# A change to a kernel

A Trainium2 kernel in Tile for eight cores. Each change is traced through the code before it is run; then its result is given, and at the end why.

## The inputs

From the reference program:

~~~python
kernel_name = 'mk_seq_preln_d1_jaxref_r8_7f64cf'
_drawn_inputs = setup_float32
def setup_float32(seed: int=0):
    np.random.seed(seed)
    _w = jnp.asarray
    def _L0_attn_setup():
        import jax, jax.numpy as jnp
        import numpy as np
        B, S, D, H = (2, 256, 256, 16)
        HD = D // H
        def _alibi_slopes(num_heads):
            ratio = 2.0 ** (-8.0 / num_heads)
            return ratio ** jnp.arange(1, num_heads + 1, dtype=jnp.float32)
        key = jax.random.key(0)
        ks = jax.random.split(key, 9)
        sd = 1.0 / np.sqrt(D)
        inp = {'x': jax.random.normal(ks[0], (B, S, D), dtype=jnp.float32)}
        for i, name in enumerate(['Wq', 'Wk', 'Wv', 'Wo']):
            inp[name] = jax.random.normal(ks[1 + i], (D, D), dtype=jnp.float32) * sd
        for i, name in enumerate(['bq', 'bk', 'bv', 'bo']):
            inp[name] = jax.random.normal(ks[5 + i], (D,), dtype=jnp.float32) * 0.02
        return inp
    _L0_attn_in = _L0_attn_setup()
    def _L0_ffn_setup():
        import jax, jax.numpy as jnp
        import numpy as np
        EPS = 1e-08
        def _quantize(w):
            gamma = jnp.mean(jnp.abs(w))
            return jnp.clip(jnp.round(w / (gamma + EPS)), -1.0, 1.0)
        def _bitlinear(x, w):
            return jnp.matmul(x, _quantize(w).T)
        key = jax.random.key(0)
        k1, k2, k3, k4 = jax.random.split(key, 4)
        d, h = (256, 704)
        x = jax.random.normal(k1, (4, 256, d), dtype=jnp.float32)
        w1 = jax.random.normal(k2, (h, d), dtype=jnp.float32)
        w2 = jax.random.normal(k3, (h, d), dtype=jnp.float32)
        w3 = jax.random.normal(k4, (d, h), dtype=jnp.float32)
        return {'x': x, 'w1': w1, 'w2': w2, 'w3': w3}
    _L0_ffn_in = _L0_ffn_setup()
    _d = {'L0_attn_x': _L0_attn_in['x'], 'L0_attn_Wq': _L0_attn_in['Wq'], 'L0_attn_bq': _L0_attn_in['bq'], 'L0_attn_Wk': _L0_attn_in['Wk'], 'L0_attn_bk': _L0_attn_in['bk'], 'L0_attn_Wv': _L0_attn_in['Wv'], 'L0_attn_bv': _L0_attn_in['bv'], 'L0_attn_Wo': _L0_attn_in['Wo'], 'L0_attn_bo': _L0_attn_in['bo'], 'L0_ffn_w1': _L0_ffn_in['w1'], 'L0_ffn_w2': _L0_ffn_in['w2'], 'L0_ffn_w3': _L0_ffn_in['w3']}
    _x0 = _d['L0_attn_x']
    _d['L0_attn_x'] = jax.random.normal(jax.random.fold_in(jax.random.key(0), 1), (1, 2048, 256), dtype=_x0.dtype)
    del _x0
    return _d
def setup_float32(seed=0):
    import zlib
    import numpy as np
    out = dict(_drawn_inputs(seed))
    spreads = {}
    factors = {'L0_attn_bq': 6.572, 'L0_attn_bk': 8.0}
    for name, (base, spread) in spreads.items():
        noise = np.random.default_rng([zlib.crc32(name.encode()), seed]).standard_normal(out[name].shape)
        drawn = base * np.exp(spread * noise) if base else spread * noise
        out[name] = jnp.asarray(drawn.astype(out[name].dtype))
    for name, factor in factors.items():
        out[name] = (out[name] * factor).astype(out[name].dtype)
    return out
def setup_inputs():
    return {k: jnp.asarray(v).astype(jnp.bfloat16) for k, v in setup_float32(0).items()}
~~~

## The kernel

This version passes the check below.

~~~python
import contextlib
import numpy as np
import ml_dtypes
import concourse.bass as bass
from concourse import mybir
BF = mybir.dt.bfloat16
F32 = mybir.dt.float32
I32 = mybir.dt.int32
ALU = mybir.AluOpType
ACTF = mybir.ActivationFunctionType
AX = mybir.AxisListType
S, D, H, HD = 2048, 256, 16, 16
NCH, CH = 4, 512
FF = 704
GROUPS = [list(range(8))]
def input_shard_spec():
    return {}
def _split_bf16(v, n):
    out = []
    r = np.asarray(v, np.float64)
    for _ in range(n):
        a = r.astype(ml_dtypes.bfloat16)
        out.append(a)
        r = r - a.astype(np.float64)
    return out
def _tables():
    j = np.arange(S)
    ka = np.zeros((2, 2, 32, S), ml_dtypes.bfloat16)
    qa = np.zeros((8, 2, 2, 32, S), ml_dtypes.bfloat16)
    for e in (16, 17):
        ka[:, :, e] = 128 * (j // 128)
        ka[:, :, e + 2] = j % 128
    ka[:, :, 20:23] = 1.0
    for c in range(8):
        for h in range(2):
            s = np.float32(2.0 ** (-8.0 / H)) ** np.float32(2 * c + h + 1)
            shi, slo = _split_bf16(s, 2)
            su = float(shi) + float(slo)
            qa[c, :, h, 16] = qa[c, :, h, 18] = shi
            qa[c, :, h, 17] = qa[c, :, h, 19] = slo
            for k, part in enumerate(_split_bf16(-su * j, 3)):
                qa[c, :, h, 20 + k] = part
    ident = np.eye(128, dtype=np.float32)
    p = np.arange(128)
    tri = np.where(p[:, None] > p[None, :], -1e30, 0.0)
    cst = np.concatenate([ident, tri], 1).astype(ml_dtypes.bfloat16)
    return ka.reshape(128, S), qa.reshape(8, 128, S), cst
def kernel(tc, ins, outs):
    nc = tc.nc
    x = ins["L0_attn_x"][0]
    out = outs[0][0]
    ka_np, qa_np, cst_np = _tables()
    ka_d = nc.inline_tensor(ka_np, name="t_ka")
    qa_d = nc.inline_tensor(qa_np, name="t_qa")
    cst_d = nc.inline_tensor(cst_np, name="t_cst")
    pid = nc.partition_id()
    def own(ap):
        return ap[bass.ds(pid, 1)].squeeze(0)
    with contextlib.ExitStack() as st:
        con = st.enter_context(tc.tile_pool(name="con", bufs=1))
        wk = st.enter_context(tc.tile_pool(name="wk", bufs=2))
        pP = st.enter_context(tc.tile_pool(name="pP", bufs=5))
        psc = st.enter_context(tc.psum_pool(name="psc", bufs=3))
        pctx = st.enter_context(tc.psum_pool(name="pctx", bufs=1))
        pm = st.enter_context(tc.psum_pool(name="pm", bufs=1))
        def ct(shape, dt, name):
            return con.tile(shape, dt, name=name)
        xg = [ct([128, 2, 512], BF, f"xg{c}") for c in range(2)]
        xg2 = ct([128, 2, 2, 512], BF, "xg2")
        gsum = ct([1, 8, 4], F32, "gsum")
        w12g = ct([128, 8, 2, 2, 88], BF, "w12g")
        w3g = ct([128, 8, 6, 32], BF, "w3g")
        cA = ct([128, 2, 128], BF, "cA")
        cB = [ct([128, 2, 64], BF, f"cB{c}") for c in range(2)]
        oA = ct([128, 8, D], BF, "oA")
        oB = [ct([64, 8, D], BF, f"oB{c}") for c in range(2)]
        shared = [t[:] for t in [xg[1], xg2, gsum, w12g, w3g, cA, oA] + cB + oB]
        st.enter_context(tc.manual_schedule())
        cc = st.enter_context(tc.collective(replica_groups=GROUPS, sems=11, shared_outs=shared))
        sem = dict(zip(("x1", "x2", "ws", "w", "c0", "c1", "c2", "c3", "oA", "oB0", "oB1"), cc.sems))
        nc.scalar.preload_act_table_set("natural_log_exp_and_others")
        xo = [ct([128, D], BF, f"xo{a}") for a in range(2)]
        xown = own(x.rearrange("(c s p) d -> s c p d", s=8, p=64))
        def load_x(a):
            nc.sync.dma_start(out=xo[a][0:64], in_=xown[2 * a])
            nc.scalar.dma_start(out=xo[a][64:128], in_=xown[2 * a + 1])
        xl = ct([128, 4, D], BF, "xl")
        nc.sync.dma_start(out=xl[:], in_=x[0:CH].rearrange("(t p) d -> p t d", p=128))
        load_x(0)
        wst = ct([128, 3, 2, 32], BF, "wst")
        wsrc = [own(ins[n].rearrange("(k p) (s e) -> s p k e", p=128, s=8)) for n in ("L0_attn_Wq", "L0_attn_Wk", "L0_attn_Wv")]
        cst = ct([128, 256], BF, "cst")
        ident = cst[:, 0:128]
        tri = cst[:, 128:256]
        bst = ct([1, 2, 32], BF, "bst")
        ka = [ct([128, CH], BF, f"ka{c}") for c in range(NCH)]
        qa = [ct([128, CH], BF, f"qa{c}") for c in range(NCH)]
        qsrc = own(qa_d)
        def load_aug(c):
            nc.sync.dma_start(out=ka[c][:], in_=ka_d[:, c * CH:(c + 1) * CH])
            nc.sync.dma_start(out=qa[c][:], in_=qsrc[:, c * CH:(c + 1) * CH])
        w12s = ct([128, 2, D], BF, "w12s")
        w3s = ct([32, FF], BF, "w3s")
        nc.scalar.dma_start(out=cst[:], in_=cst_d[:, :])
        nc.sync.dma_start(out=wst[:, 1], in_=wsrc[1])
        nc.sync.dma_start(out=wst[:, 0], in_=wsrc[0])
        for q, n in enumerate(("L0_attn_bq", "L0_attn_bk")):
            nc.sync.dma_start(out=bst[:, q], in_=own(ins[n].rearrange("(s o e) -> s o e", s=8, o=1)))
        load_aug(0)
        nc.sync.dma_start(out=wst[:, 2], in_=wsrc[2])
        for i, n in enumerate(("L0_ffn_w1", "L0_ffn_w2")):
            nc.sync.dma_start(out=w12s[0:88, i], in_=own(ins[n].rearrange("(s p) d -> s p d", s=8)))
        nc.sync.dma_start(out=w3s[:], in_=own(ins["L0_ffn_w3"].rearrange("(s p) f -> s p f", s=8)))
        load_aug(1)
        load_x(1)
        load_aug(2)
        wo = ct([128, 2, D], BF, "wo")
        for h in range(2):
            nc.sync.dma_start(out=wo[:, h], in_=ins["L0_attn_Wo"].rearrange("(r h e) d -> h r e d", r=8, h=2)[h])
        load_aug(3)
        bvt = ct([128, 2], BF, "bvt")
        for h in range(2):
            nc.sync.dma_start(out=bvt[:, h:h + 1], in_=ins["L0_attn_bv"].rearrange("(r h e o) -> h r e o", r=8, h=2, o=1)[h])
        bo = ct([1, D], BF, "bo")
        nc.sync.dma_start(out=bo[:], in_=ins["L0_attn_bo"].rearrange("(o d) -> o d", o=1))
        xB = ct([64, 2, D], BF, "xB")
        for c2 in range(2):
            nc.sync.dma_start(out=xB[:, c2], in_=xown[2 + c2])
        eps = ct([128, 1], F32, "eps")
        nc.gpsimd.memset(eps[:], 1e-5)
        wqk = ct([128, 2, 2, 2, 2, 32], BF, "wqk")
        nc.gpsimd.memset(wqk[:], 0.0)
        brow = ct([1, 2, 2, 2, 32], BF, "brow")
        nc.gpsimd.memset(brow[:], 0.0)
        vaug = [ct([128, 4, 2, 17], BF, f"vaug{c}") for c in range(NCH)]
        for c in range(NCH):
            nc.gpsimd.memset(vaug[c][:], 1.0)
        ones = ct([128, 128], BF, "ones")
        nc.gpsimd.memset(ones[:], 1.0)
        onesf = ct([128, 128], F32, "onesf")
        nc.gpsimd.memset(onesf[:], 1.0)
        wab = ct([128, 4], F32, "wab")
        nc.gpsimd.memset(wab[:], 0.0)
        for q in (1, 0):
            for r in range(2):
                nc.gpsimd.tensor_scalar(out=wqk[:, q, :, r, :, 0:16], in0=wst[:, q].rearrange("p k (h e) -> p k h e", h=2), scalar1=0.25 if q == 0 else 1.0, scalar2=None, op0=ALU.mult)
        for q in (1, 0):
            for r in range(2):
                nc.gpsimd.tensor_copy(out=brow[:, q, r, :, 0:16], in_=bst[:, q].rearrange("p (h e) -> p h e", h=2))
        QT = [ct([128, CH], BF, f"QT{c}") for c in range(NCH)]
        KT = [ct([128, CH], BF, f"KT{c}") for c in range(NCH)]
        bqk = ct([128, 2], F32, "bqk")
        xnTo = [ct([128, 2, 2, 64], BF, f"xnTo{a}") for a in range(2)]
        xnt = [ct([128, D], BF, f"xn{a}") for a in range(2)]
        stt = ct([128, 6, 6], F32, "stt")
        mv = ct([128, 6, 2], F32, "mv")
        rs = ct([128, 6, 2], F32, "rs")
        xnl = ct([128, 4, D], BF, "xnl")
        nmr = ct([128, 2], F32, "nmr")
        def stats(i, src):
            nc.vector.bn_stats(out=stt[:, i], in_=src)
            nc.vector.bn_aggr(out=mv[:, i], in_=stt[:, i])
        def rstd(a, b):
            nc.scalar.activation(rs[:, a:b, 0], mv[:, a:b, 1], ACTF.Ln, bias=eps[:])
            nc.scalar.activation(rs[:, a:b, 1], rs[:, a:b, 0], ACTF.Exp, scale=-0.5)
        def apply(eng, i, src, dst):
            eng.tensor_scalar(out=dst, in0=src, scalar1=mv[:, i, 0:1], scalar2=rs[:, i, 1:2], op0=ALU.subtract, op1=ALU.mult)
        def ln_first():
            stats(0, xl[:, 0])
            stats(4, xo[0][:])
            for t in range(1, 4):
                stats(t, xl[:, t])
            rstd(4, 5)
            apply(nc.gpsimd, 4, xo[0][:], xnt[0][:])
            rstd(0, 4)
            apply(nc.vector, 0, xl[:, 0], xnl[:, 0])
            nc.vector.scalar_tensor_tensor(out=nmr[:], in0=mv[:, 2:4, 0], scalar=-1.0, in1=rs[:, 2:4, 1], op0=ALU.mult, op1=ALU.mult)
            apply(nc.vector, 1, xl[:, 1], xnl[:, 1])
            ln_send(0, nc.scalar)
            for t in (2, 3):
                nc.scalar.activation(xnl[:, t], xl[:, t], ACTF.Identity, bias=nmr[:, t - 2:t - 1], scale=rs[:, t, 1:2])
            tps = psc.tile([128, 2, 1024], BF, name="tpx", tag="sc")
            for t in range(4):
                for k in range(2):
                    nc.tensor.transpose(tps[:, k, t * 128:(t + 1) * 128], xnl[:, t, k * 128:(k + 1) * 128], ident)
            nc.vector.tensor_copy(out=xg[0][:, 0], in_=tps[:, 0, 0:512])
            nc.scalar.copy(out=xg[0][:, 1], in_=tps[:, 1, 0:512])
        def ln_second():
            stats(5, xo[1][:])
            rstd(5, 6)
            apply(nc.gpsimd, 5, xo[1][:], xnt[1][:])
        def ln_send(a, eng):
            tp = pm.tile([128, 2, 128], BF, name="tp", tag="m")
            for k in range(2):
                nc.tensor.transpose(tp[:, k], xnt[a][:, k * 128:(k + 1) * 128], ident)
            copy = eng.copy if eng is nc.scalar else eng.tensor_copy
            copy(out=xnTo[a][:].rearrange("p c k r -> p k c r"), in_=tp[:].rearrange("p k (c r) -> p k c r", c=2))
            if a == 0:
                cc.remote_dma_broadcast_einops(xg[1][:], xnTo[0][:, 1], remote_sem=sem["x1"], repeat="R p k f -> S p k (R f)")
                cc.wait_inc(sem["x1"], 16, acquire=[xg[1][:]])
            else:
                cc.remote_dma_broadcast_einops(xg2[:].rearrange("p c k r -> p (c k) r"), xnTo[1][:].rearrange("p c k r -> p (c k) r"), remote_sem=sem["x2"], repeat="R p k f -> S p k (R f)")
                cc.wait_inc(sem["x2"], 16, acquire=[xg2[:]])
        def xnT(c, k):
            return xg[c][:, k] if c < 2 else xg2[:, c - 2, k]
        def bias_cols():
            pb = pm.tile([128, 2], F32, name="pb", tag="m")
            for q in range(2):
                nc.tensor.matmul(pb[:, q:q + 1], lhsT=brow[:, q].rearrange("p a b c -> p (a b c)"), rhs=ones[0:1, 0:1], start=True, stop=True)
            nc.vector.tensor_scalar(out=bqk[:, 0:1], in0=pb[:, 0:1], scalar1=0.25, scalar2=None, op0=ALU.mult)
            nc.vector.tensor_copy(out=bqk[:, 1:2], in_=pb[:, 1:2])
        def proj_first():
            ps = psc.tile([128, 2, 512], F32, name="ps", tag="sc")
            for q, aug in ((1, ka[0]), (0, qa[0])):
                nc.tensor.matmul(ps[:, q], lhsT=ident, rhs=aug[:], start=True, stop=False)
            for q in (1, 0):
                for k in range(2):
                    nc.tensor.matmul(ps[:, q], lhsT=wqk[:, q, k].rearrange("p a b c -> p (a b c)"), rhs=xnT(0, k), start=False, stop=(k == 1))
            nc.scalar.activation(KT[0][:], ps[:, 1], ACTF.Identity, bias=bqk[:, 1:2])
            nc.vector.tensor_scalar(out=QT[0][:], in0=ps[:, 0], scalar1=bqk[:, 0:1], scalar2=None, op0=ALU.add)
        def proj(c, q):
            ps = pm.tile([128, 512], F32, name="psm", tag="m")
            for k in range(2):
                nc.tensor.matmul(ps[:], lhsT=wqk[:, q, k].rearrange("p a b c -> p (a b c)"), rhs=xnT(c, k), start=(k == 0), stop=(k == 1))
            dst, aug = ((QT, qa), (KT, ka))[q]
            nc.vector.scalar_tensor_tensor(out=dst[c][:], in0=ps[:], scalar=bqk[:, q:q + 1], in1=aug[c][:], op0=ALU.add, op1=ALU.add)
        def proj_v(c):
            pv = pm.tile([128, 4, 32], F32, name="pv", tag="m")
            for t in range(4):
                for k in range(2):
                    nc.tensor.matmul(pv[:, t], lhsT=xnT(c, k)[:, 128 * t:128 * t + 128], rhs=wst[:, 2, k], start=(k == 0), stop=(k == 1))
            nc.vector.tensor_copy(out=vaug[c][:, :, :, 0:16], in_=pv[:].rearrange("p t (h e) -> p t h e", h=2))
        wth = ct([128, 8], F32, "wth")
        def w_sum0():
            nc.vector.tensor_reduce(out=wab[0:88, 0:2], in_=w12s[0:88], axis=AX.X, op=ALU.add, apply_absolute_value=True)
            nc.vector.tensor_reduce(out=wab[0:32, 2:3], in_=w3s[:], axis=AX.X, op=ALU.add, apply_absolute_value=True)
        def w_sum1():
            ps = pm.tile([1, 4], F32, name="ps1", tag="m")
            nc.tensor.matmul(ps[:], lhsT=onesf[:, 0:1], rhs=wab[:], start=True, stop=True)
            ws = ct([1, 4], F32, "ws")
            nc.vector.tensor_copy(out=ws[:], in_=ps[:])
            cc.remote_dma_broadcast_einops(gsum[:], ws[:], remote_sem=sem["ws"], repeat="R p f -> S p R f")
            cc.wait_inc(sem["ws"], 16, acquire=[gsum[:]])
        gsr = ct([1, 4], F32, "gsr")
        def w_thr0():
            nc.vector.tensor_reduce(out=gsr[:], in_=gsum[:].rearrange("p r f -> p f r"), axis=AX.X, op=ALU.add)
        def w_thr1():
            ps = pm.tile([128, 4], F32, name="ps2", tag="m")
            nc.tensor.matmul(ps[:], lhsT=onesf[0:1, :], rhs=gsr[:], start=True, stop=True)
            nc.vector.tensor_scalar(out=wth[:, 0:3], in0=ps[:, 0:3], scalar1=1.0 / (FF * D), scalar2=1e-8, op0=ALU.mult, op1=ALU.add)
            nc.vector.tensor_scalar(out=wth[:, 3:6], in0=wth[:, 0:3], scalar1=-0.5, scalar2=None, op0=ALU.mult)
            nc.vector.tensor_scalar(out=wth[:, 0:3], in0=wth[:, 0:3], scalar1=0.5, scalar2=None, op0=ALU.mult)
        w12q = ct([88, 2, D], BF, "w12q")
        w3q = ct([32, FF], BF, "w3q")
        w3r = ct([32, FF], BF, "w3r")
        def w_quant():
            tmp = ct([88, 2, D], BF, "wtmp")
            tmp3 = ct([32, FF], BF, "wtmp3")
            for i, (s_, t_, d_, P) in enumerate(((w12s[0:88, 0], tmp[:, 0], w12q[:, 0], 88), (w12s[0:88, 1], tmp[:, 1], w12q[:, 1], 88), (w3s[:], tmp3[:], w3r[:], 32))):
                nc.vector.tensor_scalar(out=t_, in0=s_, scalar1=wth[0:P, 3 + i:4 + i], scalar2=None, op0=ALU.is_lt)
                nc.vector.scalar_tensor_tensor(out=d_, in0=s_, scalar=wth[0:P, i:i + 1], in1=t_, op0=ALU.is_gt, op1=ALU.subtract)
            for a, b, m in ((0, 80, 5), (80, 88, 1)):
                dv = w3q[:, 8 * a:8 * b].rearrange("p (m r e) -> p r m e", m=m, r=8)
                nc.gpsimd.tensor_copy(out=dv, in_=w3r[:].rearrange("p (r h) -> p r h", r=8)[:, :, a:b].rearrange("p r (m e) -> p r m e", m=m))
        w12o = ct([128, 2, 2, 88], BF, "w12o")
        w3o = ct([128, 6, 32], BF, "w3o")
        def w_tr():
            tp = pm.tile([128, 2, 2, 88], BF, name="tpw", tag="m")
            for k in range(2):
                for i in range(2):
                    nc.tensor.transpose(tp[:, k, i], w12q[:, i, k * 128:(k + 1) * 128], ident[0:88, 0:88])
            nc.vector.tensor_copy(out=w12o[:], in_=tp[:])
        def w_tr3():
            tp = pm.tile([128, 6, 32], BF, name="tpv", tag="m")
            for m in range(6):
                n = 16 if m < 5 else 8
                nc.tensor.transpose(tp[0:8 * n, m], w3q[:, 128 * m:128 * m + 8 * n], ident[0:32, 0:32])
            nc.vector.tensor_copy(out=w3o[:, 0:5], in_=tp[:, 0:5])
            nc.vector.tensor_copy(out=w3o[0:64, 5], in_=tp[0:64, 5])
            cc.remote_dma_broadcast_einops(w12g[:].rearrange("p s k i h -> p s (k i h)"), w12o[:].rearrange("p k i h -> p (k i h)"), remote_sem=sem["w"], repeat="R p f -> S p R f")
            cc.remote_dma_broadcast_einops(w3g[:].rearrange("p s m d -> p s (m d)"), w3o[:].rearrange("p m d -> p (m d)"), remote_sem=sem["w"], repeat="R p f -> S p R f")
            cc.wait_inc(sem["w"], 32, acquire=[w12g[:], w3g[:]])
        w12T = ct([128, 2, 2, FF], BF, "w12T")
        def w_local():
            for k in range(2):
                for i in range(2):
                    nc.gpsimd.tensor_copy(out=w12T[:, k, i, 0:640].rearrange("p (m r e) -> p r m e", m=5, r=8), in_=w12g[:, :, k, i, 0:80].rearrange("p r (m e) -> p r m e", m=5))
                    nc.gpsimd.tensor_copy(out=w12T[:, k, i, 640:704].rearrange("p (r e) -> p r e", r=8), in_=w12g[:, :, k, i, 80:88])
        nc.gpsimd.memset(w3o[64:128, 5], 0.0)
        xbA = ct([128, D], F32, "xbA")
        xbB = ct([64, 2, D], F32, "xbB")
        def resid():
            bvb = ct([128, 2, 128], BF, "bvb")
            for h in range(2):
                nc.vector.tensor_scalar(out=bvb[:, h], in0=ones[:], scalar1=bvt[:, h:h + 1], scalar2=None, op0=ALU.mult)
            pb = pm.tile([128, D], F32, name="pbb", tag="m")
            nc.tensor.matmul(pb[:], lhsT=bvb[:, 0], rhs=wo[:, 0], start=True, stop=False)
            nc.tensor.matmul(pb[:], lhsT=bvb[:, 1], rhs=wo[:, 1], start=False, stop=False)
            nc.tensor.matmul(pb[:], lhsT=ones[0:1, :], rhs=bo[:], start=False, stop=True)
            nc.vector.tensor_tensor(out=xbA[:], in0=xo[0][:], in1=pb[:], op=ALU.add)
            for c in range(2):
                nc.vector.tensor_tensor(out=xbB[:, c], in0=xB[:, c], in1=pb[0:64], op=ALU.add)
        glist = []
        for c in range(NCH):
            banks = []
            for kb in range(4 * c):
                for h in range(2):
                    banks.append([(h, kb, 0)])
            for h in range(2):
                banks.append([(h, 4 * c, 0)])
            for h in range(2):
                banks.append([(h, 4 * c + 1, 128), (h, 4 * c + 3, 384)])
            for h in range(2):
                banks.append([(h, 4 * c + 2, 256)])
            gs = [banks[i:i + 2] for i in range(0, len(banks), 2)]
            for i, g in enumerate(gs):
                glist.append((c, g, i == 0, i == len(gs) - 1))
        G = len(glist)
        sct, ptt, cxt = {}, {}, {}
        def scores(gis):
            for gi in gis:
                c, g, _, _ = glist[gi]
                sc = sct[gi] = psc.tile([128, 2, 512], F32, name="sc", tag="sc")
                for b, pieces in enumerate(g):
                    off = 0
                    for (h, kb, q0) in pieces:
                        if kb >= 4 * c:
                            nc.tensor.matmul(sc[:, b, off:off + 128], lhsT=ident, rhs=tri, start=off == 0, stop=False, skip_group_check=True)
                        off += 512 - q0
            for gi in gis:
                c, g, _, _ = glist[gi]
                sc = sct[gi]
                for b, pieces in enumerate(g):
                    off = 0
                    for (h, kb, q0) in pieces:
                        n = 512 - q0
                        rg = (kb % 2) * 2 + h
                        pr = slice(32 * rg, 32 * rg + 32)
                        nc.tensor.matmul(sc[:, b, off:off + n], lhsT=KT[kb // 4][pr, (kb % 4) * 128:(kb % 4 + 1) * 128], rhs=QT[c][pr, q0:512], start=kb < 4 * c, stop=True, skip_group_check=True, tile_position=(32 * rg, 0))
                        off += n
        def expo(gi):
            g = glist[gi][1]
            w = sum(512 - q0 for (_, _, q0) in g[0])
            pt = ptt[gi] = pP.tile([128, 2, 512], BF, name="pt")
            nc.scalar.activation(pt[:, :, 0:w], sct[gi][:, :, 0:w], ACTF.Exp)
        def av(gi):
            c, g, first, last = glist[gi]
            if first:
                cxt[c] = pctx.tile([128, 4, 2, 32], F32, name="cx")
            cx = cxt[c]
            for b, pieces in enumerate(g):
                off = 0
                for (h, kb, q0) in pieces:
                    for t in range(q0 // 128, 4):
                        nc.tensor.matmul(cx[:, t, h, 0:17], lhsT=ptt[gi][:, b, off:off + 128], rhs=vaug[kb // 4][:, kb % 4, h], start=first, stop=last, skip_group_check=True)
                        first = False
                        off += 128
            if last:
                normalise(c)
        cT = [ct([32, 512], BF, f"cT{c}") for c in range(NCH)]
        def normalise(c):
            cx = cxt[c]
            rz = wk.tile([128, 4, 2, 1], F32, name="rz")
            cn = wk.tile([128, 4, 2, 16], BF, name="cn")
            if c < NCH - 1:
                cs = wk.tile([128, 4, 2, 17], F32, name="cs")
                nc.vector.tensor_copy(out=cs[:], in_=cx[:, :, :, 0:17])
            else:
                cs = cx
            nc.vector.reciprocal(out=rz[:], in_=cs[:, :, :, 16:17])
            nc.vector.tensor_tensor(out=cn[:], in0=cs[:, :, :, 0:16], in1=rz[:].broadcast_to([128, 4, 2, 16]), op=ALU.mult)
            def rest():
                tp = pm.tile([32, 512], BF, name="tpc", tag="m")
                for t in range(4):
                    nc.tensor.transpose(tp[:, t * 128:(t + 1) * 128], cn[:, t].rearrange("p h e -> p (h e)"), ident)
                nc.vector.tensor_copy(out=cT[c][:], in_=tp[:])
                dst = cA[:, :, 64 * c:64 * c + 64] if c < 2 else cB[c - 2][:]
                for h in range(2):
                    cc.remote_dma_broadcast_einops(dst[:, h], cT[c][16 * h:16 * h + 16], remote_sem=sem[f"c{c}"], rearrange="R p (S f) -> S (R p) f")
                cc.wait_inc(sem[f"c{c}"], 32, acquire=[dst])
            pending.append(rest)
        pending = []
        def ffn_steps(P, cl, xb, oall, osem, stores, tail):
            S_ = {}
            nm = osem
            def s_wo():
                po = pm.tile([P, D], F32, name="po", tag="m")
                for h in range(2):
                    nc.tensor.matmul(po[:], lhsT=cl[:, h], rhs=wo[:, h], start=(h == 0), stop=(h == 1))
                y = S_["y"] = ct([P, D], F32, "y" + nm)
                nc.vector.tensor_tensor(out=y[:], in0=po[:], in1=xb, op=ALU.add)
                stt = ct([P, 6], F32, "st" + nm)
                mv = ct([P, 2], F32, "mv" + nm)
                sm = ct([P, 4], F32, "sm" + nm)
                nc.vector.bn_stats(out=stt[:], in_=y[:])
                nc.vector.bn_aggr(out=mv[:], in_=stt[:])
                r = sm[:, 1:2]
                if tail:
                    nc.scalar.activation(sm[:, 0:1], mv[:, 1:2], ACTF.Ln, bias=eps[0:P])
                    nc.scalar.activation(r, sm[:, 0:1], ACTF.Exp, scale=-0.5)
                    nc.scalar.preload_act_table_set("exp_and_others")
                else:
                    nc.vector.tensor_scalar(out=sm[:, 0:1], in0=mv[:, 1:2], scalar1=1e-5, scalar2=None, op0=ALU.add)
                    ri = r.bitcast(I32)
                    nc.vector.tensor_scalar(out=sm[:, 2:3], in0=sm[:, 0:1], scalar1=-0.5, scalar2=None, op0=ALU.mult)
                    nc.vector.tensor_scalar(out=ri, in0=sm[:, 0:1].bitcast(I32), scalar1=1, scalar2=None, op0=ALU.logical_shift_right)
                    nc.vector.tensor_scalar(out=ri, in0=ri, scalar1=-1.0, scalar2=float(0x5F3759DF), op0=ALU.mult, op1=ALU.add)
                    for _ in range(2):
                        nc.vector.tensor_scalar(out=sm[:, 3:4], in0=r, scalar1=r, scalar2=sm[:, 2:3], op0=ALU.mult, op1=ALU.mult)
                        nc.vector.tensor_scalar(out=r, in0=sm[:, 3:4], scalar1=1.5, scalar2=r, op0=ALU.add, op1=ALU.mult)
                xn2 = S_["xn2"] = ct([P, D], BF, "xn2" + nm)
                nc.vector.tensor_scalar(out=xn2[:], in0=y[:], scalar1=mv[:, 0:1], scalar2=r, op0=ALU.subtract, op1=ALU.mult)
            def s_tr():
                tp = pm.tile([128, 2, P], BF, name="tp2", tag="m")
                for k in range(2):
                    nc.tensor.transpose(tp[:, k], S_["xn2"][:, k * 128:(k + 1) * 128], ident[0:P, 0:P])
                x2T = S_["x2T"] = ct([128, 2, P], BF, "x2T" + nm)
                nc.vector.tensor_copy(out=x2T[:], in_=tp[:])
                S_["th"] = ct([128, 6, P], F32, "th" + nm)
                S_["hd"] = ct([128, 6, P], BF, "hd" + nm)
            def mm1(i, ms):
                f = pm.tile([128, len(ms), P], F32, name="f", tag="m") if not (tail and i == 1) else pctx.tile([128, len(ms), P], F32, name="f2", tag="cx")
                for j, m in enumerate(ms):
                    n = 16 if m < 5 else 8
                    for k in range(2):
                        nc.tensor.matmul(f[0:8 * n, j], lhsT=w12T[:, k, i, 128 * m:128 * m + 8 * n], rhs=S_["x2T"][:, k], start=(k == 0), stop=(k == 1))
                return f
            def parts(ms):
                full = [m for m in ms if m < 5]
                r = [(128, slice(full[0], full[-1] + 1), slice(0, len(full)))]
                if 5 in ms:
                    r.append((64, slice(5, 6), slice(len(full), len(full) + 1)))
                return r
            def s_f1(ms):
                f = mm1(0, ms)
                for (pp, a, b) in parts(ms):
                    nc.scalar.activation(S_["th"][0:pp, a], f[0:pp, b], ACTF.Tanh, scale=0.5)
            def s_f2(ms):
                f = mm1(1, ms)
                for (pp, a, b) in parts(ms):
                    nc.vector.scalar_tensor_tensor(out=S_["hd"][0:pp, a], in0=S_["th"][0:pp, a], scalar=1.0, in1=f[0:pp, b], op0=ALU.add, op1=ALU.mult)
            def s_o():
                p2 = pm.tile([P, D], F32, name="p2", tag="m")
                for m in range(6):
                    pp = 128 if m < 5 else 64
                    nc.tensor.matmul(p2[:], lhsT=S_["hd"][0:pp, m], rhs=w3g[0:pp, :, m], start=(m == 0), stop=(m == 5))
                ob = ct([P, D], BF, "ob" + nm)
                nc.vector.scalar_tensor_tensor(out=ob[:], in0=p2[:], scalar=0.5, in1=S_["y"][:], op0=ALU.mult, op1=ALU.add)
                cc.remote_dma_broadcast_einops(oall[:], ob[:], remote_sem=sem[osem], repeat="R p f -> S p R f")
                cc.wait_inc(sem[osem], 16, acquire=[oall[:]])
                for c, a in stores:
                    nc.sync.dma_start(out=out[c * CH:(c + 1) * CH, :].rearrange("(r p) d -> p r d", r=8), in_=oall[a:a + 64])
            if P == 128:
                mid = [lambda ms=ms, f=f: f(ms) for ms in ((0, 1, 2), (3, 4, 5)) for f in (s_f1, s_f2)]
            else:
                mid = [lambda: s_f1(range(6)), lambda: s_f2(range(6))]
            return [s_wo, s_tr] + mid + [s_o]
        fA = ffn_steps(128, cA, xbA[:], oA, "oA", ((0, 0), (1, 64)), False)
        fB = ffn_steps(64, cB[0], xbB[:, 0], oB[0], "oB0", ((2, 0),), False)
        fC = ffn_steps(64, cB[1], xbB[:, 1], oB[1], "oB1", ((3, 0),), True)
        def flush():
            while pending:
                pending.pop(0)()
        bias_cols()
        ln_first()
        nc.scalar.preload_act_table_set("exp_and_others")
        proj_first()
        P = lambda c, q: (lambda: proj(c, q))
        V = lambda c: (lambda: proj_v(c))
        fill = {
            0: [P(1, 1)],
            1: [P(1, 0), V(0)],
            2: [V(1), w_sum0],
            3: [w_sum1],
            4: [lambda: ln_send(1, nc.vector)],
            6: [flush, w_thr0],
            7: [P(2, 1)],
            8: [P(2, 0)],
            9: [V(2), w_thr1, w_quant],
            10: [],
            11: [w_tr],
            12: [w_tr3],
            13: [flush],
            14: [P(3, 1)],
            15: [P(3, 0), w_local],
            16: [resid],
            17: [fA[0]],
            18: [V(3)],
            20: [fA[1]],
            21: [fA[2]],
            23: [fA[3]],
            24: [fA[4]],
            26: [flush, fA[5]],
            27: [fA[6]],
            29: [fB[0]],
            32: [fB[1]],
            33: [fB[2]],
            35: [fB[3], fB[4]],
        }
        npair = (G + 1) // 2
        for p in range(npair):
            gis = [g for g in (2 * p, 2 * p + 1) if g < G]
            scores(gis)
            for g in gis:
                expo(g)
            for j in range(2):
                if p == 0 and j == 0:
                    ln_second()
                if p > 0:
                    av(2 * p - 2 + j)
                for f in fill.get(2 * p + j, ()):
                    f()
        nc.scalar.preload_act_table_set("natural_log_exp_and_others")
        for g in range(2 * npair - 2, G):
            av(g)
        flush()
        for f in fC:
            f()
~~~

## The check

Each version is built for the chip and then run in the instruction-level simulator with its race detector on. The run must end, and the outputs must be finite and agree with the reference within bounds. A version can fail by a data race, a semaphore race, a deadlock, NaN or inf, wrong values, a read of memory that it has not written, or a refusal by the build. The simulator fills memory that was never written with NaN and refuses most reads of bytes that still belong to an earlier tile. Tile gives a tile its slot at its first write; tiles of one tag take their slots in the order in which the code first writes them, while other ready work may be reordered; a deadlock over slots is found when the kernel is built.

## Change 1, to the kernel above

~~~diff
--- before.py
+++ after.py
@@ -25,21 +25,21 @@
     return out
 def _tables():
     j = np.arange(S)
-    ka = np.zeros((2, 2, 32, S), ml_dtypes.bfloat16)
-    qa = np.zeros((8, 2, 2, 32, S), ml_dtypes.bfloat16)
+    ka = np.zeros((2, 64, S), ml_dtypes.bfloat16)
+    qa = np.zeros((8, 2, 64, S), ml_dtypes.bfloat16)
     for e in (16, 17):
-        ka[:, :, e] = 128 * (j // 128)
-        ka[:, :, e + 2] = j % 128
-    ka[:, :, 20:23] = 1.0
+        ka[:, e] = 128 * (j // 128)
+        ka[:, e + 2] = j % 128
+    ka[:, 20:23] = 1.0
     for c in range(8):
         for h in range(2):
             s = np.float32(2.0 ** (-8.0 / H)) ** np.float32(2 * c + h + 1)
             shi, slo = _split_bf16(s, 2)
             su = float(shi) + float(slo)
-            qa[c, :, h, 16] = qa[c, :, h, 18] = shi
-            qa[c, :, h, 17] = qa[c, :, h, 19] = slo
+            qa[c, h, 16] = qa[c, h, 18] = shi
+            qa[c, h, 17] = qa[c, h, 19] = slo
             for k, part in enumerate(_split_bf16(-su * j, 3)):
-                qa[c, :, h, 20 + k] = part
+                qa[c, h, 20 + k] = part
     ident = np.eye(128, dtype=np.float32)
     p = np.arange(128)
     tri = np.where(p[:, None] > p[None, :], -1e30, 0.0)
@@ -82,11 +82,11 @@
         xo = [ct([128, D], BF, f"xo{a}") for a in range(2)]
         xown = own(x.rearrange("(c s p) d -> s c p d", s=8, p=64))
         def load_x(a):
-            nc.sync.dma_start(out=xo[a][0:64], in_=xown[2 * a])
-            nc.scalar.dma_start(out=xo[a][64:128], in_=xown[2 * a + 1])
+            for c2 in range(2):
+                nc.sync.dma_start(out=xo[a][64 * c2:64 * c2 + 64], in_=xown[2 * a + c2])
         xl = ct([128, 4, D], BF, "xl")
         nc.sync.dma_start(out=xl[:], in_=x[0:CH].rearrange("(t p) d -> p t d", p=128))
-        load_x(0)
+        nc.scalar.dma_start(out=xo[0][0:64], in_=xown[1])
         wst = ct([128, 3, 2, 32], BF, "wst")
         wsrc = [own(ins[n].rearrange("(k p) (s e) -> s p k e", p=128, s=8)) for n in ("L0_attn_Wq", "L0_attn_Wk", "L0_attn_Wv")]
         cst = ct([128, 256], BF, "cst")
@@ -102,18 +102,19 @@
         w12s = ct([128, 2, D], BF, "w12s")
         w3s = ct([32, FF], BF, "w3s")
         nc.scalar.dma_start(out=cst[:], in_=cst_d[:, :])
+        for q, n in enumerate(("L0_attn_bq", "L0_attn_bk")):
+            nc.sync.dma_start(out=bst[:, q], in_=own(ins[n].rearrange("(s o e) -> s o e", s=8, o=1)))
         nc.sync.dma_start(out=wst[:, 1], in_=wsrc[1])
         nc.sync.dma_start(out=wst[:, 0], in_=wsrc[0])
-        for q, n in enumerate(("L0_attn_bq", "L0_attn_bk")):
-            nc.sync.dma_start(out=bst[:, q], in_=own(ins[n].rearrange("(s o e) -> s o e", s=8, o=1)))
         load_aug(0)
+        load_x(1)
         nc.sync.dma_start(out=wst[:, 2], in_=wsrc[2])
         for i, n in enumerate(("L0_ffn_w1", "L0_ffn_w2")):
             nc.sync.dma_start(out=w12s[0:88, i], in_=own(ins[n].rearrange("(s p) d -> s p d", s=8)))
         nc.sync.dma_start(out=w3s[:], in_=own(ins["L0_ffn_w3"].rearrange("(s p) f -> s p f", s=8)))
         load_aug(1)
-        load_x(1)
         load_aug(2)
+        nc.sync.dma_start(out=xo[0][64:128], in_=xown[0])
         wo = ct([128, 2, D], BF, "wo")
         for h in range(2):
             nc.sync.dma_start(out=wo[:, h], in_=ins["L0_attn_Wo"].rearrange("(r h e) d -> h r e d", r=8, h=2)[h])
@@ -128,9 +129,9 @@
             nc.sync.dma_start(out=xB[:, c2], in_=xown[2 + c2])
         eps = ct([128, 1], F32, "eps")
         nc.gpsimd.memset(eps[:], 1e-5)
-        wqk = ct([128, 2, 2, 2, 2, 32], BF, "wqk")
+        wqk = ct([128, 2, 2, 2, 64], BF, "wqk")
         nc.gpsimd.memset(wqk[:], 0.0)
-        brow = ct([1, 2, 2, 2, 32], BF, "brow")
+        brow = ct([1, 2, 2, 64], BF, "brow")
         nc.gpsimd.memset(brow[:], 0.0)
         vaug = [ct([128, 4, 2, 17], BF, f"vaug{c}") for c in range(NCH)]
         for c in range(NCH):
@@ -141,12 +142,6 @@
         nc.gpsimd.memset(onesf[:], 1.0)
         wab = ct([128, 4], F32, "wab")
         nc.gpsimd.memset(wab[:], 0.0)
-        for q in (1, 0):
-            for r in range(2):
-                nc.gpsimd.tensor_scalar(out=wqk[:, q, :, r, :, 0:16], in0=wst[:, q].rearrange("p k (h e) -> p k h e", h=2), scalar1=0.25 if q == 0 else 1.0, scalar2=None, op0=ALU.mult)
-        for q in (1, 0):
-            for r in range(2):
-                nc.gpsimd.tensor_copy(out=brow[:, q, r, :, 0:16], in_=bst[:, q].rearrange("p (h e) -> p h e", h=2))
         QT = [ct([128, CH], BF, f"QT{c}") for c in range(NCH)]
         KT = [ct([128, CH], BF, f"KT{c}") for c in range(NCH)]
         bqk = ct([128, 2], F32, "bqk")
@@ -158,47 +153,53 @@
         xnl = ct([128, 4, D], BF, "xnl")
         nmr = ct([128, 2], F32, "nmr")
         def stats(i, src):
-            nc.vector.bn_stats(out=stt[:, i], in_=src)
-            nc.vector.bn_aggr(out=mv[:, i], in_=stt[:, i])
+            P = src.shape[0]
+            nc.vector.bn_stats(out=stt[0:P, i], in_=src)
+            nc.vector.bn_aggr(out=mv[0:P, i], in_=stt[0:P, i])
         def rstd(a, b):
-            nc.scalar.activation(rs[:, a:b, 0], mv[:, a:b, 1], ACTF.Ln, bias=eps[:])
-            nc.scalar.activation(rs[:, a:b, 1], rs[:, a:b, 0], ACTF.Exp, scale=-0.5)
+            P = 64 if a == 4 else 128
+            nc.scalar.activation(rs[0:P, a:b, 0], mv[0:P, a:b, 1], ACTF.Ln, bias=eps[0:P])
+            nc.scalar.activation(rs[0:P, a:b, 1], rs[0:P, a:b, 0], ACTF.Exp, scale=-0.5)
         def apply(eng, i, src, dst):
-            eng.tensor_scalar(out=dst, in0=src, scalar1=mv[:, i, 0:1], scalar2=rs[:, i, 1:2], op0=ALU.subtract, op1=ALU.mult)
+            P = dst.shape[0]
+            eng.tensor_scalar(out=dst, in0=src, scalar1=mv[0:P, i, 0:1], scalar2=rs[0:P, i, 1:2], op0=ALU.subtract, op1=ALU.mult)
         def ln_first():
-            stats(0, xl[:, 0])
-            stats(4, xo[0][:])
-            for t in range(1, 4):
+            for t in range(4):
                 stats(t, xl[:, t])
+            rstd(0, 4)
+            stats(4, xo[0][0:64])
             rstd(4, 5)
-            apply(nc.gpsimd, 4, xo[0][:], xnt[0][:])
-            rstd(0, 4)
             apply(nc.vector, 0, xl[:, 0], xnl[:, 0])
             nc.vector.scalar_tensor_tensor(out=nmr[:], in0=mv[:, 2:4, 0], scalar=-1.0, in1=rs[:, 2:4, 1], op0=ALU.mult, op1=ALU.mult)
             apply(nc.vector, 1, xl[:, 1], xnl[:, 1])
-            ln_send(0, nc.scalar)
+            apply(nc.vector, 4, xo[0][0:64], xnt[0][0:64])
             for t in (2, 3):
                 nc.scalar.activation(xnl[:, t], xl[:, t], ACTF.Identity, bias=nmr[:, t - 2:t - 1], scale=rs[:, t, 1:2])
+            for q in (1, 0):
+                nc.vector.tensor_scalar(out=wqk[:, q, :, :, 0:16], in0=wst[:, q].rearrange("p k (h e) -> p k h e", h=2), scalar1=0.25 if q == 0 else 1.0, scalar2=None, op0=ALU.mult)
+                nc.gpsimd.tensor_copy(out=brow[:, q, :, 0:16], in_=bst[:, q].rearrange("p (h e) -> p h e", h=2))
             tps = psc.tile([128, 2, 1024], BF, name="tpx", tag="sc")
             for t in range(4):
                 for k in range(2):
                     nc.tensor.transpose(tps[:, k, t * 128:(t + 1) * 128], xnl[:, t, k * 128:(k + 1) * 128], ident)
             nc.vector.tensor_copy(out=xg[0][:, 0], in_=tps[:, 0, 0:512])
             nc.scalar.copy(out=xg[0][:, 1], in_=tps[:, 1, 0:512])
+            bias_cols()
         def ln_second():
             stats(5, xo[1][:])
             rstd(5, 6)
-            apply(nc.gpsimd, 5, xo[1][:], xnt[1][:])
-        def ln_send(a, eng):
-            tp = pm.tile([128, 2, 128], BF, name="tp", tag="m")
+            apply(nc.vector, 5, xo[1][:], xnt[1][:])
+        def ln_send(a):
+            P = (64, 128)[a]
+            tp = pm.tile([128, 2, P], BF, name="tp", tag="m")
             for k in range(2):
-                nc.tensor.transpose(tp[:, k], xnt[a][:, k * 128:(k + 1) * 128], ident)
-            copy = eng.copy if eng is nc.scalar else eng.tensor_copy
-            copy(out=xnTo[a][:].rearrange("p c k r -> p k c r"), in_=tp[:].rearrange("p k (c r) -> p k c r", c=2))
+                nc.tensor.transpose(tp[:, k], xnt[a][0:P, k * 128:(k + 1) * 128], ident[0:P, 0:P])
             if a == 0:
+                nc.vector.tensor_copy(out=xnTo[0][:, 1], in_=tp[:])
                 cc.remote_dma_broadcast_einops(xg[1][:], xnTo[0][:, 1], remote_sem=sem["x1"], repeat="R p k f -> S p k (R f)")
                 cc.wait_inc(sem["x1"], 16, acquire=[xg[1][:]])
             else:
+                nc.vector.tensor_copy(out=xnTo[1][:].rearrange("p c k r -> p k c r"), in_=tp[:].rearrange("p k (c r) -> p k c r", c=2))
                 cc.remote_dma_broadcast_einops(xg2[:].rearrange("p c k r -> p (c k) r"), xnTo[1][:].rearrange("p c k r -> p (c k) r"), remote_sem=sem["x2"], repeat="R p k f -> S p k (R f)")
                 cc.wait_inc(sem["x2"], 16, acquire=[xg2[:]])
         def xnT(c, k):
@@ -206,7 +207,7 @@
         def bias_cols():
             pb = pm.tile([128, 2], F32, name="pb", tag="m")
             for q in range(2):
-                nc.tensor.matmul(pb[:, q:q + 1], lhsT=brow[:, q].rearrange("p a b c -> p (a b c)"), rhs=ones[0:1, 0:1], start=True, stop=True)
+                nc.tensor.matmul(pb[:, q:q + 1], lhsT=brow[:, q].rearrange("p a b -> p (a b)"), rhs=ones[0:1, 0:1], start=True, stop=True)
             nc.vector.tensor_scalar(out=bqk[:, 0:1], in0=pb[:, 0:1], scalar1=0.25, scalar2=None, op0=ALU.mult)
             nc.vector.tensor_copy(out=bqk[:, 1:2], in_=pb[:, 1:2])
         def proj_first():
@@ -215,13 +216,13 @@
                 nc.tensor.matmul(ps[:, q], lhsT=ident, rhs=aug[:], start=True, stop=False)
             for q in (1, 0):
                 for k in range(2):
-                    nc.tensor.matmul(ps[:, q], lhsT=wqk[:, q, k].rearrange("p a b c -> p (a b c)"), rhs=xnT(0, k), start=False, stop=(k == 1))
+                    nc.tensor.matmul(ps[:, q], lhsT=wqk[:, q, k].rearrange("p a b -> p (a b)"), rhs=xnT(0, k), start=False, stop=(k == 1))
             nc.scalar.activation(KT[0][:], ps[:, 1], ACTF.Identity, bias=bqk[:, 1:2])
             nc.vector.tensor_scalar(out=QT[0][:], in0=ps[:, 0], scalar1=bqk[:, 0:1], scalar2=None, op0=ALU.add)
         def proj(c, q):
             ps = pm.tile([128, 512], F32, name="psm", tag="m")
             for k in range(2):
-                nc.tensor.matmul(ps[:], lhsT=wqk[:, q, k].rearrange("p a b c -> p (a b c)"), rhs=xnT(c, k), start=(k == 0), stop=(k == 1))
+                nc.tensor.matmul(ps[:], lhsT=wqk[:, q, k].rearrange("p a b -> p (a b)"), rhs=xnT(c, k), start=(k == 0), stop=(k == 1))
             dst, aug = ((QT, qa), (KT, ka))[q]
             nc.vector.scalar_tensor_tensor(out=dst[c][:], in0=ps[:], scalar=bqk[:, q:q + 1], in1=aug[c][:], op0=ALU.add, op1=ALU.add)
         def proj_v(c):
@@ -231,10 +232,22 @@
                     nc.tensor.matmul(pv[:, t], lhsT=xnT(c, k)[:, 128 * t:128 * t + 128], rhs=wst[:, 2, k], start=(k == 0), stop=(k == 1))
             nc.vector.tensor_copy(out=vaug[c][:, :, :, 0:16], in_=pv[:].rearrange("p t (h e) -> p t h e", h=2))
         wth = ct([128, 8], F32, "wth")
+        I16 = mybir.dt.int16
+        wa12 = ct([88, 2 * D], BF, "wa12")
+        wa3 = ct([32, FF], BF, "wa3")
         def w_sum0():
-            nc.vector.tensor_reduce(out=wab[0:88, 0:2], in_=w12s[0:88], axis=AX.X, op=ALU.add, apply_absolute_value=True)
-            nc.vector.tensor_reduce(out=wab[0:32, 2:3], in_=w3s[:], axis=AX.X, op=ALU.add, apply_absolute_value=True)
+            for d_, s_ in ((wa12[:], w12s[0:88].rearrange("p i d -> p (i d)")), (wa3[:], w3s[:])):
+                nc.vector.tensor_scalar(out=d_.bitcast(I16), in0=s_.bitcast(I16), scalar1=0x7FFF, scalar2=None, op0=ALU.bitwise_and)
         def w_sum1():
+            pa = pm.tile([128, 4], F32, name="pa", tag="m")
+            for i in range(2):
+                for k in range(2):
+                    nc.tensor.matmul(pa[:, i:i + 1], lhsT=wa12[:, i * D + 128 * k:i * D + 128 * k + 128], rhs=ones[0:88, 0:1], start=(k == 0), stop=(k == 1), skip_group_check=True)
+            for m in range(6):
+                n = 128 if m < 5 else 64
+                nc.tensor.matmul(pa[0:n, 2:3], lhsT=wa3[:, 128 * m:128 * m + n], rhs=ones[0:32, 0:1], start=(m == 0), stop=(m == 5), skip_group_check=True)
+            nc.vector.tensor_copy(out=wab[:, 0:3], in_=pa[:, 0:3])
+        def w_sum2():
             ps = pm.tile([1, 4], F32, name="ps1", tag="m")
             nc.tensor.matmul(ps[:], lhsT=onesf[:, 0:1], rhs=wab[:], start=True, stop=True)
             ws = ct([1, 4], F32, "ws")
@@ -334,9 +347,8 @@
                     off = 0
                     for (h, kb, q0) in pieces:
                         n = 512 - q0
-                        rg = (kb % 2) * 2 + h
-                        pr = slice(32 * rg, 32 * rg + 32)
-                        nc.tensor.matmul(sc[:, b, off:off + n], lhsT=KT[kb // 4][pr, (kb % 4) * 128:(kb % 4 + 1) * 128], rhs=QT[c][pr, q0:512], start=kb < 4 * c, stop=True, skip_group_check=True, tile_position=(32 * rg, 0))
+                        pr = slice(64 * h, 64 * h + 64)
+                        nc.tensor.matmul(sc[:, b, off:off + n], lhsT=KT[kb // 4][pr, (kb % 4) * 128:(kb % 4 + 1) * 128], rhs=QT[c][pr, q0:512], start=kb < 4 * c, stop=True, skip_group_check=True, tile_position=(64 * h, 0))
                         off += n
         def expo(gi):
             g = glist[gi][1]
@@ -374,7 +386,7 @@
                 for t in range(4):
                     nc.tensor.transpose(tp[:, t * 128:(t + 1) * 128], cn[:, t].rearrange("p h e -> p (h e)"), ident)
                 nc.vector.tensor_copy(out=cT[c][:], in_=tp[:])
-                dst = cA[:, :, 64 * c:64 * c + 64] if c < 2 else cB[c - 2][:]
+                dst = cA[:, :, 64 * (1 - c):64 * (2 - c)] if c < 2 else cB[c - 2][:]
                 for h in range(2):
                     cc.remote_dma_broadcast_einops(dst[:, h], cT[c][16 * h:16 * h + 16], remote_sem=sem[f"c{c}"], rearrange="R p (S f) -> S (R p) f")
                 cc.wait_inc(sem[f"c{c}"], 32, acquire=[dst])
@@ -455,46 +467,49 @@
             else:
                 mid = [lambda: s_f1(range(6)), lambda: s_f2(range(6))]
             return [s_wo, s_tr] + mid + [s_o]
-        fA = ffn_steps(128, cA, xbA[:], oA, "oA", ((0, 0), (1, 64)), False)
+        fA = ffn_steps(128, cA, xbA[:], oA, "oA", ((1, 0), (0, 64)), False)
         fB = ffn_steps(64, cB[0], xbB[:, 0], oB[0], "oB0", ((2, 0),), False)
         fC = ffn_steps(64, cB[1], xbB[:, 1], oB[1], "oB1", ((3, 0),), True)
         def flush():
             while pending:
                 pending.pop(0)()
-        bias_cols()
+        zz = ct([128, 512], BF, "zz")
+        nc.vector.memset(zz[:], 0.0)
+        warm = psc.tile([128, 2, 512], F32, name="warm", tag="sc")
+        for i in range(9):
+            nc.tensor.matmul(warm[:, i % 2], lhsT=zz[:, 0:128], rhs=zz[:], start=True, stop=True)
         ln_first()
-        nc.scalar.preload_act_table_set("exp_and_others")
         proj_first()
+        ln_send(0)
         P = lambda c, q: (lambda: proj(c, q))
         V = lambda c: (lambda: proj_v(c))
         fill = {
-            0: [P(1, 1)],
-            1: [P(1, 0), V(0)],
-            2: [V(1), w_sum0],
-            3: [w_sum1],
-            4: [lambda: ln_send(1, nc.vector)],
-            6: [flush, w_thr0],
+            0: [],
+            1: [V(0), P(1, 1)],
+            2: [P(1, 0)],
+            3: [V(1), lambda: ln_send(1), w_sum0],
+            5: [flush],
+            4: [w_sum1],
+            6: [w_sum2],
             7: [P(2, 1)],
-            8: [P(2, 0)],
-            9: [V(2), w_thr1, w_quant],
-            10: [],
-            11: [w_tr],
-            12: [w_tr3],
-            13: [flush],
-            14: [P(3, 1)],
-            15: [P(3, 0), w_local],
-            16: [resid],
-            17: [fA[0]],
-            18: [V(3)],
-            20: [fA[1]],
-            21: [fA[2]],
-            23: [fA[3]],
-            24: [fA[4]],
-            26: [flush, fA[5]],
-            27: [fA[6]],
-            29: [fB[0]],
-            32: [fB[1]],
-            33: [fB[2]],
+            9: [P(2, 0), w_thr0],
+            10: [V(2), w_thr1],
+            11: [w_quant],
+            13: [flush, w_tr],
+            14: [w_tr3],
+            15: [P(3, 1)],
+            17: [P(3, 0), w_local],
+            18: [resid],
+            19: [V(3), fA[0]],
+            22: [fA[1]],
+            23: [fA[2]],
+            25: [flush, fA[3]],
+            27: [fA[4]],
+            29: [fA[5]],
+            30: [fA[6]],
+            31: [fB[0]],
+            33: [fB[1]],
+            34: [fB[2]],
             35: [fB[3], fB[4]],
         }
         npair = (G + 1) // 2
@@ -506,6 +521,7 @@
             for j in range(2):
                 if p == 0 and j == 0:
                     ln_second()
+                    nc.scalar.preload_act_table_set("exp_and_others")
                 if p > 0:
                     av(2 * p - 2 + j)
                 for f in fill.get(2 * p + j, ()):
~~~

### Trace

1. Hunks in order.
 - `_tables`: the augmentation tables go from two 32-row copies per head to one 64-row block per head, still 128 rows.
 - Loads: `xo[0][0:64]` takes `xown[1]` early, `xo[0][64:128]` takes `xown[0]` late; `load_x(1)` moves up and uses sync only; bias loads move up.
 - `wqk`, `brow`: the `r` axis goes, the inner axis becomes 64; the fills move into `ln_first`, on vector and gpsimd.
 - `stats`, `rstd`, `apply`: partition counts of 64 or 128; `ln_send` takes P of 64 or 128 and loses its engine argument; `bias_cols` is called inside `ln_first`.
 - `w_sum0/1/2`: absolute value by int16 AND into `wa12`, `wa3`, column sums by matmul into `pa` (tag "m"), then `wab`.
 - `scores`: 64-row slices, tile position (64h, 0).
 - `cA` halves swapped, fA's stores swapped; new `zz`, and `warm` in tag "sc".
 - `ln_send(0)` after `proj_first`; the whole `fill` schedule is renumbered.

2. Head layout. Columns of `wqk[:, q, k]` flatten (2, 64): head h occupies 64h..64h+63, with data at 0:16. The table puts the position terms at rows 16..22 of the same 64-row block. The slice `64 * h:64 * h + 64` contracts exactly these, and the other rows are zero through the two memsets and `np.zeros`. Before, one 32-row copy held the same nonzero terms. The score is the same sum.

3. Chunk halves. `ln_send(0)` normalises `xo[0][0:64]` = `xown[1]`, chunk 1, and fills `xnTo[0][:, 1]`, shape [128, 2, 64], matching `tp` at P=64. Context for c=0 lands in `cA` columns 64:128 and c=1 in 0:64. `xbA` adds `xo[0]`, whose rows 0:64 are chunk 1 and 64:128 chunk 0. Stores `((1, 0), (0, 64))` agree. `xo[0][64:128]` is first read by `resid`, after its load in program order, so Tile tracks the dependency.

4. Statistics. `rstd(4, 5)` uses P=64, the rows that `stats(4, xo[0][0:64])` wrote; `rstd(0, 4)` and `rstd(5, 6)` use 128. Nothing reads `mv[64:128, 4]`. The set loaded at the start has both Ln and Exp by the Trainium skill's ScalarE page, so the Exp of the first pair may run before the switch that now follows `ln_second`.

5. Absolute sums. Is the AND legal? The Trainium skill, on VectorE operands, says bit-vector mode passes raw bits and immediates raw, so 0x7FFF clears the bf16 sign. For `pa`, columns 0 and 1 each get two matmuls: start then accumulate. Column 2 gets m=0 with start over 128 partitions, then m=1..4, then m=5 over 0:64: 5·128+64 = 704 columns. A later start clears only written-bits, not data, per the skill's PSUM page, and the earlier columns are finished by then. Partitions 64:128 of column 2 never see a stop, but that page says `last_mm` has no effect, and the group check is switched off. `wab[:, 3]` stays zero from the memset. The sum over partitions gives the same totals. This place closes.

6. PSUM slots. `psc` has 3×2 banks, `pctx` 1, `pm` 1: 8. Tag "sc" is first written by `warm`, then `tpx`, `ps`, then score tiles. `warm` has no reader and frees after its ninth matmul. `zz` is memset before. No cycle arises there. The new SBUF tiles add 1024+1024+1408 bytes per partition, small growth.

7. The schedule. Group numbers by hand: chunk 0 has 6 banks, so groups 0..2; chunk 1 has 8+6=14, groups 3..9; chunk 2 has 22, groups 10..20; chunk 3 has 30, groups 21..35; G=36, 18 pairs. Within pair p the order is `scores(gis)`, `expo`, then for j=0,1: `av(2 * p - 2 + j)` and `fill.get(2 * p + j, ())`. Thus an entry at key s of an even pair start comes after the scores of groups s and s+1.

8. Is each chunk's QT written before its first score group? Chunk 3: group 21 is in pair 10, whose scores precede keys 20 and 21; `P(3, 0)` is at 17, so it is earlier. Chunk 2: group 10 is in pair 5, scores precede keys 10 and 11; `P(2, 0)` is at 9, just in time. Chunk 1: group 3 is in pair 1, `gis` = [2, 3]; its scores precede keys 2 and 3. The new entries are `1: [V(0), P(1, 1)]` and `2: [P(1, 0)]`. `proj(1, 1)` writes KT[1]; `proj(1, 0)` writes QT[1]. The latter runs at key 2, after `scores([2, 3])`.

9. Does group 3 truly read QT[1]? Its first banks come from `for kb in range(4 * c)` with c=1, kb=0, h=0 and 1: pieces (0,0,0) and (1,0,0). The matmul takes `rhs=QT[c][pr, q0:512]` = QT[1][64h:64h+64, 0:512]. The only writer of QT[1] is the `scalar_tensor_tensor` in `proj(1, 0)`; `proj_first` writes QT[0] only, and no memset covers QT. In the version before, `P(1, 0)` sat at key 1, in pair 0, ahead of these scores. Dependencies follow the traced order, so the later write can only be held behind this read, never the reverse. The block is under `manual_schedule`, and nothing printed would hoist the projection.

10. Remaining schedule. KT[1] is first read by group 7 (pair 3), written at key 1. `vaug[0]` at key 1 precedes `av(0)` at key 2; `vaug[1]` at key 3 precedes `av(7)` at 9. `normalise` queues rests at keys 4, 11 and 22; flushes at 5, 13 and 25 precede `fA[0]` at 19 and `fB[0]` at 31. `w_thr0` at 9 follows `w_sum2` at 6; `w_quant` at 11, `w_tr` at 13, `w_tr3` at 14, `w_local` at 17 precede `fA[2]` at 23. All seven fA and five fB steps occur once, in order.

11. Weighing. The layout, sums, halves and slots hold. The read of QT[1] by group 3 before any write is certain on every schedule and comes early, in pair 1. QT[1] is a tile of its own with no earlier bytes, so the first symptom forecast is a read of never-written memory, found at the build or in the simulator; NaN in the scores would be only its consequence.

Verdict before the run: it reads memory that it has not written, or goes out of bounds (chance of passing: 3 in 100).

### Result

The version read memory that it had not written, or went out of bounds.

~~~text
concourse.bass_interp.WorkerFailure: Worker process crashed during simulation: 1 (exit code 1), 2 (exit code 1), 3 (exit code 1), 4 (exit code 1), 5 (exit code 1), 6 (exit code 1), 7 (exit code 1), 8 (exit code 1)
Worker 1 raised RuntimeError: Attempt to read data for sbuf tensor QT1_207 (id: 49) accessed memory that's uninitialized
(The other workers' errors are in this exception's `raised`, and on stderr.)
~~~

## Trying a fix

Steps 8 and 9 found this fault. `QT1_207` in Worker 1's message is the tile `QT[1]`, read by group 3's score matmuls in pair 1, while `P(1, 0)` stands at key 2. It has to run by key 1.

~~~diff
--- before.py
+++ after.py
@@ -486,6 +486,6 @@
         fill = {
             0: [],
-            1: [V(0), P(1, 1)],
-            2: [P(1, 0)],
+            1: [V(0), P(1, 1), P(1, 0)],
+            2: [],
             3: [V(1), lambda: ln_send(1), w_sum0],
             5: [flush],
~~~

Key 1 ends before `scores([2, 3])`, so `QT[1]` is written when group 3 reads it. `xg[1]` is already sent by `ln_send(0)`, and tag "m" only takes its tiles in turn: `pv`, `psm`, `psm`. `QT[2]` and `QT[3]` are written at keys 9 and 17, before groups 10 and 21. What remains is a second fault that the early crash hid, such as in the int16 AND or the group in `pa`; both look sound by the code. Chance of passing: 88 in 100.

The patched version passed the check.

The run confirms that the misplaced projection was the only fault the check finds here; the patched version was not run on a chip. The patch cures the fault: the write of `QT[1]` now comes before its first read. It gives up the change's placing of `P(1, 0)` among pair 1's fills, behind the scores of groups 2 and 3. By the code key 0 would serve as well, since `ln_send(0)` is traced before it; that placing was not run.

## Why change 1 failed

The rule is write before first read in program order; it comes from the code and the message. Tile keeps the traced order of accesses that conflict, so a write traced after the read can only wait for it. Before the change, `1: [P(1, 0), V(0)]` kept the projection in pair 0. On a chip group 3 would multiply by whatever bytes lay there and give wrong scores (not run).

The trace in hindsight. Steps 8 and 9 decided it. Two statements are false. Step 3 says that `ln_send(0)` normalises `xo[0][0:64]`; `apply(nc.vector, 4, xo[0][0:64], xnt[0][0:64])` in `ln_first` does that, and `ln_send(0)` transposes and sends its result. The other stands in step 10: "flushes at 5, 13 and 25 precede `fA[0]` at 19". The flush at 25 comes after key 19; those at 5 and 13 precede it, and they are what `fA[0]` needs, since `cA` takes chunks 0 and 1. The 25 flush precedes `fB[0]` at 31. The result settles that the simulator, not the build, stopped the version. The patched version shows that the layout, absolute sums and swapped halves pass together in the simulator.

To carry over. When a fill schedule keyed by step is renumbered, compute for each `QT` and `KT` tile the group that first reads it, and check that its writer's key falls in an earlier pair, because `scores` runs before the keys of its own pair. A like rule holds for `vaug[c]`, which a fill also writes: it needs a key before that of the first `av` that reads it, because `av` runs before the fills of its own key.
